# A change to a kernel

A Trainium2 kernel in raw Bass. Each change is traced through the code before it is run; then its result is given, and at the end why.

## The inputs

From the reference program:

~~~python
kernel_name = 'mk_conv_attn_hybrid_d2_conv_nchw256_fb07f7'
~~~

The reference program's inputs, by name, type and shape:

~~~text
x: float32 [2, 256, 48, 48]
L0_conv_q_w: float32 [512, 256]
L0_conv_k_w: float32 [512, 256]
L0_conv_v_w: float32 [512, 256]
L0_conv_out_w: float32 [256, 512]
L0_conv_lambda_q1: float32 [8, 32]
L0_conv_lambda_k1: float32 [8, 32]
L0_conv_lambda_q2: float32 [8, 32]
L0_conv_lambda_k2: float32 [8, 32]
L0_conv_rms_scale: float32 [1, 1, 64]
L1_attn_qkv_w: float32 [256, 768]
L1_attn_qkv_b: float32 [768]
L1_attn_o_w: float32 [256, 256]
L1_attn_o_b: float32 [256]
L1_attn_ffn_w1: float32 [256, 1024]
L1_attn_ffn_b1: float32 [1024]
L1_attn_ffn_w2: float32 [1024, 256]
L1_attn_ffn_b2: float32 [256]
L1_attn_rq_w: float32 [256, 256]
L1_attn_rq_b: float32 [256]
L1_attn_rk_w: float32 [256, 256]
L1_attn_rk_b: float32 [256]
L1_attn_rv_w: float32 [256, 256]
L1_attn_rv_b: float32 [256]
L1_attn_ro_w: float32 [256, 256]
L1_attn_ro_b: float32 [256]
L1_attn_cg_w: float32 [512, 256]
L1_attn_cg_b: float32 [256]
L1_attn_ln1_g: float32 [256]
L1_attn_ln1_b: float32 [256]
L1_attn_ln2_g: float32 [256]
L1_attn_ln2_b: float32 [256]
L1_attn_ln3_g: float32 [256]
L1_attn_ln3_b: float32 [256]
L1_ffn_attention_mask: float32 [8, 1, 1, 4096]
L1_ffn_wr: float32 [256, 1]
L1_ffn_br: float32 [1]
L1_ffn_w1: float32 [256, 1024]
L1_ffn_b1: float32 [1024]
L1_ffn_w2: float32 [1024, 256]
L1_ffn_b2: float32 [256]
~~~

## The kernel

This version passes the check below. Parts that the changes do not touch are left out, as marked.

~~~python
import math
from contextlib import ExitStack
import concourse.bass as bass
from concourse import mybir
F32 = mybir.dt.float32
F32R = mybir.dt.float32r
BF16 = mybir.dt.bfloat16
ALU = mybir.AluOpType
ACT = mybir.ActivationFunctionType
AX = mybir.AxisListType
P = 128
B = 2
C = 256
KC = C // P
N = 48 * 48
T = 384
NC = N // T
SUB = T // P
NT = N // P
H0 = 8
HD = 32
VD = 2 * HD
# ... lines 23 to 28 left out
    def __init__(self, eng, sem, base=0):
        self.eng, self.sem, self.base, self.n = eng, sem, base, 0
    def link(self, ins, pad=None):
# ... lines 32 to 36 left out
def tools(nc, ctx, tag):
    def sb(name, shape, dt=F32):
        return ctx.enter_context(nc.sbuf_tensor(f"{tag}_{name}", shape, dt))
    def ps(name, shape):
        return ctx.enter_context(nc.psum_tensor(f"{tag}_{name}", shape, F32))
    used = []
    def sem(name):
        used.append(ctx.enter_context(nc.semaphore(f"{tag}_{name}")))
        return used[-1]
# ... lines 46 to 53 left out
def norm_and_project(nc, x, wqk, wv, gmat, qk_hi, qk_lo, v_rows):
    MQK = 4 * C // P
    QB, VB = 4, 3
    with ExitStack() as ctx:
        sb, ps, sem = tools(nc, ctx, "proj")
# ... lines 59 to 74 left out
        hi = [sb(f"hi{i}", [P, MQK, T], F32R) for i in range(2)]
        lo = [sb(f"lo{i}", [P, MQK, T], F32R) for i in range(2)]
# ... lines 77 to 196 left out
def differential_attention(nc, qk_hi, qk_lo, v_rows, lambdas, ident, fold, o_rows):
    PARTS = 3
# ... lines 199 to 201 left out
    BANKS = 3
    PBUF = 6
    LOADS = 2 * 2 * PARTS + 1
# ... lines 205 to 207 left out
    SCALE = HD ** -0.5
    on_dve = [g for g in range(STEPS) if g % 4 == 3]
    on_pool = [g for g in range(STEPS) if g not in on_dve]
    ND, NPOOL = len(on_dve) - 1, len(on_pool) - 1
    with ExitStack() as ctx:
        sb, ps, sem = tools(nc, ctx, "diff")
        ks = [[sb(f"ks{i}{j}", [ROWS + 1, N], F32R) for j in range(2)] for i in range(2)]
        qs = [[sb(f"qs{i}{j}", [ROWS + 1, N], F32R) for j in range(2)] for i in range(2)]
        vs = [sb(f"vs{i}", [P, NT, 2, VD]) for i in range(2)]
        q_now = sb("q_now", [ROWS, 2, T], F32R)
        probs = [sb(f"probs{i}", [P, 2 * T]) for i in range(PBUF)]
# ... lines 219 to 222 left out
        maxes = sb("maxes", [P, 2 * SUB, NC])
        neg_max = sb("neg_max", [P, 2 * SUB])
        out_sb = sb("out", [P, T])
        recip = sb("recip", [P, T])
        normed = sb("normed", [P, T])
# ... lines 228 to 237 left out
        scores = [ps(f"scores{i}", [P, 512]) for i in range(BANKS)]
        max_ps = [ps(f"max{i}", [P, 512]) for i in range(BANKS)]
        out_ps = ps("out_ps", [P, 512])
        misc = ps("misc", [P, 512])
        s_const, s_ones, s_lam, s_lamexp, s_lamready = (sem(n) for n in (
            "const", "ones", "lam_step", "lam_exp", "lam_ready"))
        s_ld = [sem(f"loaded{i}") for i in range(2)]
        s_vs, s_qnow = sem("values_ready"), sem("q_now_ready")
        s_st, s_exp, s_pv, s_accp, s_accd = (sem(n) for n in (
            "scores_mm", "exp_done", "pv_mm", "sum_pool_done", "sum_dve_done"))
        s_mx, s_red, s_neg, s_rows, s_row = (sem(n) for n in (
            "max_mm", "max_taken", "neg_max_ready", "rows_mm", "rows_placed"))
        s_oev, s_l, s_rec, s_norm, s_comb, s_cout, s_st_o = (sem(n) for n in (
            "out_taken", "sums_mm", "recip_done", "normed_ready", "combined_mm", "combined_taken", "stored"))
# ... lines 252 to 255 left out
        def units_at(g):
            return list(range(sum(per_step[:g]), sum(per_step[:g + 1])))
        with nc.Block() as block:
            @block.sync
            def _(sp):
# ... lines 261 to 285 left out
            def _(pe):
# ... lines 287 to 293 left out
                def score_step(par, q, c, g):
                    if g == 0:
                        pe.wait_ge(s_row, q * 2 + 2)
                    for j in range(2):
                        pe.wait_ge(s_exp, (q * STEPS + g) * 2 + j + 1)
                        pe.matmul(scores[(2 * g + j) % BANKS][:, 0:T], ks[par][j][:, g * P:(g + 1) * P],
                                  qs[par][j][:, bass.ds(c * T, T)], start=True, stop=True).then_inc(s_st, 1)
                def max_unit(par, q1, u):
                    j, s, k = u // (SUB * NC), u // NC % SUB, u % NC
                    if u % (SUB * NC) == 0:
                        pe.wait_ge(s_qnow, q1 * 2 + j + 1)
                    pe.wait_ge(s_red, q1 * UNITS + u + 1)
                    pe.matmul(max_ps[u % BANKS][:, 0:T], q_now[:, j, s * P:(s + 1) * P],
                              ks[par][j][0:ROWS, k * T:(k + 1) * T], start=True, stop=True).then_inc(s_mx, 1)
                def pv_step(par, q, g, n=None):
                    if g == 0 and n is not None:
                        pe.wait_ge(s_vs, n + 1)
                    if g == 0:
                        pe.wait_ge(s_oev, q)
                    pe.wait_ge(s_exp, (q * STEPS + g) * 2 + 2 + BANKS)
                    for j in range(2):
                        mm = pe.matmul(out_ps[64 * j:64 * j + VD, 0:T], vs[par][:, g, j, :],
                                       probs[g % PBUF][:, j * T:(j + 1) * T], start=g == 0, stop=g == STEPS - 1,
                                       tile_position=(0, 64 * j))
                    mm.then_inc(s_pv, 1)
                def rows(q1, first=False):
                    if not first:
                        pe.wait_ge(s_cout, q1 - 1)
                    pe.wait_ge(s_neg, q1 + 1)
                    for j in range(2):
                        for s in range(SUB):
                            mm = pe.matmul(misc[32 * j:32 * j + 1, s * P:(s + 1) * P],
                                           neg_max[:, j * SUB + s:j * SUB + s + 1], ident_sb[:],
                                           start=True, stop=True, tile_position=(0, 32 * j))
                    mm.then_inc(s_rows, 1)
                def sums(q):
                    pe.wait_ge(s_row, q * 2 + 4)
                    pe.wait_ge(s_accp, (q + 2) * NPOOL)
                    pe.wait_ge(s_accd, (q + 2) * ND)
                    for j in range(2):
                        for k, part in enumerate((sum_pool, sum_dve)):
                            mm = pe.matmul(misc[64 * j:64 * j + VD, 0:T], ones[:],
                                           part[:, j * T:(j + 1) * T], start=k == 0, stop=k == 1,
                                           tile_position=(0, 64 * j))
                    mm.then_inc(s_l, 1)
# ... lines 339 to 341 left out
                def slot(par, q, c, next_par, n=None):
                    for g in range(STEPS):
                        units = units_at(g)
# ... lines 345 to 376 left out
            def _(act):
# ... lines 378 to 389 left out
                def take_out(q):
                    act.wait_ge(s_norm, q + 1)
                    act.wait_ge(s_pv, (q + 1) * STEPS + PBUF)
                    act.activation(out_sb[:], out_ps[:, 0:T], ACT.Copy).then_inc(s_oev, 1)
# ... lines 394 to 400 left out
                def slot(par, q, next_par, c1, n_prev, c_prev):
                    for g in range(STEPS):
# ... lines 403 to 408 left out
                        lap = 1 if g >= PBUF else 0
# ... lines 410 to 445 left out
            def _(dve):
# ... lines 447 to 469 left out
                def max_unit(q1, u):
                    dve.wait_ge(s_mx, (q1 + 1) * UNITS + u + 1)
                    dve.tensor_reduce(maxes[:, u // NC:u // NC + 1, u % NC], max_ps[u % BANKS][:, 0:T], AX.X,
                                      ALU.max).then_inc(s_red, 1)
                def negate(q1):
                    dve.wait_ge(s_rows, q1)
                    dve.wait_ge(s_red, q1 * UNITS + UNITS + BANKS)
                    dve.tensor_reduce(neg_max[:], maxes[:], AX.X, ALU.max, negate=True).then_inc(s_neg, 1)
                def add_up(q, g):
# ... lines 479 to 483 left out
                    acc = probs[on_dve[0] % PBUF] if i == 1 else run_dve
                    to = sum_dve if i == ND else run_dve
                    dve.tensor_tensor(to[:], acc[:], probs[g % PBUF][:], ALU.add).then_inc(s_accd, 1)
                def invert(q, s):
                    if s == 0:
                        dve.wait_ge(s_l, q + 1)
                        dve.wait_ge(s_norm, q + 1)
                    dve.reciprocal(recip[:, s * P:(s + 1) * P], misc[:, s * P:(s + 1) * P]).then_inc(s_rec, 1)
                def normalise(q):
                    dve.wait_ge(s_oev, q + 1)
                    dve.wait_ge(s_rec, (q + 1) * SUB)
                    dve.tensor_tensor(normed[:], out_sb[:], recip[:], ALU.mult).then_inc(s_norm, 1)
# ... lines 496 to 531 left out
            def _(pool):
                pool.sem_inc(s_accp, 2 * NPOOL)
                pool.memset(sum_pool[:], 1.0).then_inc(s_ones, 1)
                def slot(q):
                    for i, g in enumerate(on_pool):
                        if i == 0:
                            continue
                        pool.wait_ge(s_exp, (q * STEPS + g) * 2 + 2 + BANKS)
                        pool.wait_ge(s_accp, (q + 1) * NPOOL + i - 1)
                        acc = probs[on_pool[0] % PBUF] if i == 1 else run_pool
                        to = sum_pool if i == NPOOL else run_pool
                        pool.tensor_tensor(to[:], acc[:], probs[g % PBUF][:], ALU.add).then_inc(s_accp, 1)
# ... lines 544 to 547 left out
def head_norm_and_layer1_inputs(nc, a, o_rows, t_rows, a_t, qk_hi, qk_lo, v_rows):
    MO = 2 * C // P
    MQK = 2 * C // P
    with ExitStack() as ctx:
        sb, ps, sem = tools(nc, ctx, "mid")
# ... lines 553 to 575 left out
        hi = [sb(f"hi{i}", [P, MQK, T], F32R) for i in L]
        lo = [sb(f"lo{i}", [P, MQK, T], F32R) for i in L]
# ... lines 578 to 580 left out
        s_ld = [sem(f"loaded{i}") for i in L]
# ... lines 582 to 589 left out
        with nc.Block() as block:
            @block.sync
            def _(sp):
                for i in L:
                    sp.sem_inc(s_st_t[i], 1)
                    sp.sem_inc(s_st_q[i], 1)
                    sp.sem_inc(s_st_v[i], 1)
                for dst, src in ((wo, a["out_w"]), (wqk, a["wqk1"]), (wv, a["wv1"]), (qk_bias, a["qk_bias1"]),
                                 (to_heads, a["to_heads"]), (from_heads, a["from_heads"]),
                                 (mean_mat, a["mean_mat"]), (gain, a["rms_scale"])):
                    sp.dma_start(dst[:], src).then_inc(s_w, 16)
                sp.dma_start(v_bias[:], a["v_bias1"].partition_broadcast(P)).then_inc(s_w, 16)
                with sp.Fori(0, NC) as c:
                    cols = bass.ds(c * T, T)
                    for i in L:
                        sp.wait_ge(s_t, nth(c, i))
                        for h in range(2):
                            sp.dma_start(o_in[i][h * VD:(h + 1) * VD, :, :],
                                         o_rows[:, bass.ds(1 + i * H0 + h, MO, step=2), cols]
                                         ).then_inc(s_ld[i], 16)
                        sp.dma_start(x_in[i][:], a["x"][i].rearrange("(k p) n -> p k n", p=P)[:, :, cols]
                                     ).then_inc(s_ld[i], 16)
# ... lines 612 to 617 left out
                    for i in L:
                        sp.wait_ge(s_lo, nth(c, i) * MQK)
                        sp.dma_start(qk_hi[i].rearrange("(m p) n -> p m n", p=P)[:, :, cols],
                                     hi[i][:].bitcast(F32)).then_inc(s_st_q[i], 16)
                        sp.dma_start(qk_lo[i].rearrange("(m p) n -> p m n", p=P)[:, :, cols],
                                     lo[i][:].bitcast(F32)).then_inc(s_st_q[i], 16)
# ... lines 624 to 632 left out
            def _(pe):
# ... lines 634 to 682 left out
            def _(act):
                act.wait_ge(s_eps, 1)
                act.wait_ge(s_w, 16 * 9)
                with act.Fori(0, NC) as c:
                    for i in L:
                        act.wait_ge(s_ld[i], (c + 1) * 48)
# ... lines 689 to 699 left out
                    for i in L:
                        act.wait_ge(s_st_q[i], c * 32 + 1)
                        for m in range(MQK):
                            act.wait_ge(s_qk, nth(c, i) * MQK - (MQK - 1) + m)
                            act.activation(hi[i][:, m, :], bank[i][m][:, 0:T], ACT.Identity,
                                           bias=qk_bias[:, m:m + 1]).then_inc(s_hi, 1)
            @block.vector
            def _(dve):
                dve.sem_inc(s_t, B)
                dve.sem_inc(s_vout, B)
                dve.memset(eps[:], LN_EPS).then_inc(s_eps, 1)
                dve.wait_ge(s_w, 16 * 9)
                dve.tensor_scalar(gain[:], gain[:], 1.0 - LAMBDA_INIT, None, ALU.mult).then_inc(s_gain, 1)
                dve.wait_ge(s_gain, 1)
                with dve.Fori(0, NC) as c:
                    for i in L:
                        dve.wait_ge(s_hstd, nth(c, i))
                        dve.reciprocal(h_rstd[i][:], h_std[i][:]).then_inc(s_hrstd, 1)
                    for i in L:
                        dve.wait_ge(s_bc, nth(c, i))
                        for m in range(MO):
                            ins = dve.scalar_tensor_tensor(out=o_norm[i][:, m, :], in0=o_in[i][:, m, :],
                                                           scalar=gain[:, 0:1], in1=bank[i][m][:, 0:T],
                                                           op0=ALU.mult, op1=ALU.mult)
                        ins.then_inc(s_onorm, 1)
                    for i in L:
                        dve.wait_ge(s_y, nth(c, i))
                        dve.wait_ge(s_st_t[i], c * 32 + 1)
                        for k in range(KC):
                            ins = dve.tensor_tensor(t[i][:, k, :], x_in[i][:, k, :], bank[i][k][:, 0:T], ALU.add)
# ... lines 730 to 733 left out
                            ins = dve.tensor_tensor(dev[i][:, k, :], t[i][:, k, :], bank[i][2][:, 0:T], ALU.subtract)
                        ins.then_inc(s_dev, 1)
                    for i in L:
                        dve.wait_ge(s_std, nth(c, i))
                        dve.reciprocal(rstd[i][:], std[i][:]).then_inc(s_rstd, 1)
                        dve.wait_ge(s_rstd, nth(c, i))
                        for k in range(KC):
                            ins = dve.tensor_tensor(ln[i][:, k, :], dev[i][:, k, :], rstd[i][:], ALU.mult)
                        ins.then_inc(s_ln, 1)
                    for i in L:
                        for m in range(MQK):
                            dve.wait_ge(s_hi, nth(c, i) * MQK - (MQK - 1) + m)
                            dve.scalar_tensor_tensor(out=lo[i][:, m, :], in0=bank[i][m][:, 0:T],
                                                     scalar=qk_bias[:, m:m + 1], in1=hi[i][:, m, :].bitcast(F32),
                                                     op0=ALU.add, op1=ALU.subtract).then_inc(s_lo, 1)
                    for i in L:
                        dve.wait_ge(s_v, nth(c, i))
                        dve.wait_ge(s_st_v[i], c * 16 + 1)
                        for s in range(SUB):
                            ins = dve.tensor_tensor(v_out[i][:, s, :], bank[i][s][:, 0:C], v_bias[:], ALU.add)
                        ins.then_inc(s_vout, 1)
# ... lines 755 to 786 stand in the diff
        normed = [sb(f"normed{i}", [P, T]) for i in range(2)]
        ones = sb("ones", [P, DH])
        ident_sb = sb("ident", [P, P])
# ... lines 790 to 801 stand in the diff
        s_oev, s_l, s_rec, s_norm = (sem(n) for n in ("out_taken", "sums_mm", "recip_done", "normed_ready"))
        s_store = [sem(f"stored{i}") for i in range(2)]
        with nc.Block() as block:
            @block.sync
            def _(sp):
# ... lines 807 to 839 stand in the diff
                pe.sem_inc(s_rows, 1)
# ... lines 841 to 996 stand in the diff
                for s in range(SUB):
                    ins = pool.affine_select(out=mask_q[:, s, :], in_=mask_q[:, s, :], compare_op=ALU.is_ge,
                                             fill=MASKED, base=s * P, pattern=[[-1, T]], channel_multiplier=1)
                ins.then_inc(s_mask, 1)
                for s in range(SUB):
# ... lines 1002 to 1016 stand in the diff
    LNS = 3
    WEIGHTS = 24
    with ExitStack() as ctx:
        sb, ps, sem = tools(nc, ctx, "rec")
        L = range(B)
        w = {n: sb(n, [P, KC, C]) for n in ("o_w", "rq_w", "rk_w", "rv_w", "ro_w")}
        w["cg_w"] = sb("cg_w", [P, 2 * KC, C])
        w["ffn_w1"] = sb("ffn_w1", [P, KC, 4 * C])
        w["ffn_w2"] = sb("ffn_w2", [P, FF, C])
        cols = {n: sb(n, [P, KC]) for n in ("o_b", "rq_b", "rk_b", "ro_b", "cg_b", "ffn_b2", "ln1_g", "ln1_b",
                                            "ln2_g", "ln2_b", "ln3_g", "ln3_b")}
        cols["ffn_b1"] = sb("ffn_b1", [P, FF])
        rv_bias = sb("rv_bias", [P, C])
        mean_mat = sb("mean_mat", [P, P])
        ident = sb("ident", [P, P])
        half_cg_b = sb("half_cg_b", [P, KC])
        eps = sb("eps", [P, 1])
        tri = sb("tri", [P, 2 * T])
        gain = [cols["ln1_g"], cols["ln2_g"], cols["ln3_g"]]
        bias = [cols["ln1_b"], cols["ln2_b"], cols["ln3_b"]]
# ... lines 1037 to 1039 left out
        res, par, dev, sq, nm, dn, seq, mrg, t2 = (per_lane(n, [P, KC, T]) for n in (
            "res", "par", "dev", "sq", "nm", "dn", "seq", "mrg", "t2"))
# ... lines 1042 to 1046 left out
        at = [[sb(f"at{i}{k}", [P, 2 * T]) for k in range(2)] for i in L]
        state = per_lane("state", [P, KC, P])
        bank = [[ps(f"bank{i}{k}", [P, 512]) for k in range(4)] for i in L]
        s_w, s_set = sem("weights"), sem("set_up")
        s_ld = [sem(f"loaded{i}") for i in L]
        s_st = [sem(f"stored{i}") for i in L]
# ... lines 1053 to 1057 left out
        (s_a, s_at, s_oe, s_upd, s_num, s_den, s_state, s_rden, s_rec, s_ro, s_gate, s_th, s_diff, s_gated, s_mrg,
# ... lines 1059 to 1067 left out
        def project(pe, to, weight, src, tiles, m):
            for k in range(tiles):
                mm = pe.matmul(to[:, 0:T], weight[:, k, m * P:(m + 1) * P], src(k), start=k == 0, stop=k == tiles - 1)
            return mm
        with nc.Block() as block:
            @block.sync
            def _(sp):
                for i in L:
                    sp.sem_inc(s_st[i], 1)
                loads = [(w[n], a[n]) for n in w] + [(cols[n], a[n]) for n in cols] + [
                    (mean_mat, a["mean_mat"]), (ident, a["ident"])]
                assert len(loads) + 1 == WEIGHTS
                for dst, src in loads:
                    sp.dma_start(dst[:], src).then_inc(s_w, 16)
                sp.dma_start(rv_bias[:], a["rv_b"].partition_broadcast(P)).then_inc(s_w, 16)
                with sp.Fori(0, NC) as c:
                    at_c = bass.ds(c * T, T)
                    for i in L:
                        sp.wait_ge(s_t2, nth(c, i))
                        for dst, src in ((o, o_t), (x, a_t), (t, t_t)):
                            sp.dma_start(dst[i][:], src[i].rearrange("(k p) n -> p k n", p=P)[:, :, at_c]
                                         ).then_inc(s_ld[i], 16)
                    for i in L:
                        sp.wait_ge(s_t2, nth(c + 1, i))
                        sp.dma_start(t2_t[i].rearrange("(k p) n -> p k n", p=P)[:, :, at_c], t2[i][:]
                                     ).then_inc(s_st[i], 16)
                for i in L:
                    sp.wait_ge(s_st[i], NC * 16 + 1)
            @block.tensor
            def _(pe):
# ... lines 1098 to 1113 left out
                with pe.Fori(0, NC) as c:
                    for i in L:
                        pe.wait_ge(s_ld[i], (c + 1) * 48)
# ... lines 1117 to 1143 left out
                    for h in range(HN):
                        half, base = h // 2, DH * (h % 2)
                        rows = slice(base, base + DH)
# ... lines 1147 to 1174 left out
                    for i in L:
                        pe.wait_ge(s_rec, nth(c, i))
# ... lines 1177 to 1202 left out
            def _(act):
                act.wait_ge(s_w, 16 * WEIGHTS)
                act.wait_ge(s_set, 6)
                act.sem_inc(s_num, B)
                act.activation(half_cg_b[:], cols["cg_b"][:], ACT.Copy, scale=0.5).then_inc(s_cgb, 1)
# ... lines 1208 to 1221 left out
                with act.Fori(0, NC) as c:
# ... lines 1223 to 1229 left out
                    for i in L:
                        act.wait_ge(s_zmin, nth(c, i))
                        act.activation(fm[i][:], hid[i][:, 4:8, :], ACT.Exp).then_inc(s_zexp, 1)
# ... lines 1233 to 1259 left out
            def _(dve):
# ... lines 1261 to 1354 left out
            def _(pool):
# ... lines 1356 to 1360 left out
def routed_ffn(nc, a, t_t, logits, base_t, delta_t):
    FF = 4 * C // P
    WEIGHTS = 7
    with ExitStack() as ctx:
        sb, ps, sem = tools(nc, ctx, "ffn")
# ... lines 1366 to 1378 left out
        row = [sb(f"row{i}", [1, T]) for i in L]
        bank = [[ps(f"bank{i}{k}", [P, 512]) for k in range(4)] for i in L]
        s_w, s_set = sem("weights"), sem("set_up")
        s_ld = [sem(f"loaded{i}") for i in L]
        s_st = [sem(f"stored{i}") for i in L]
        (s_mean, s_dev, s_sq, s_var, s_std, s_rstd, s_x, s_logit, s_row, s_base, s_h, s_gelu, s_f, s_delta) = (
            sem(n) for n in ("mean_mm", "dev_ready", "dev_squared", "var_mm", "std_ready", "rstd_ready", "x_ready",
                             "logit_mm", "row_ready", "base_ready", "hidden_mm", "hidden_ready", "ffn_mm",
                             "delta_ready"))
        with nc.Block() as block:
            @block.sync
            def _(sp):
# ... lines 1391 to 1414 left out
            def _(pe):
# ... lines 1416 to 1454 left out
            def _(act):
# ... lines 1456 to 1482 left out
            def _(dve):
# ... lines 1484 to 1504 left out
def select_and_merge(nc, logits, factors, ident, base_t, delta_t, out):
    KEPT = N // 2 - 1
    with ExitStack() as ctx:
        sb, ps, sem = tools(nc, ctx, "pick")
        L = range(B)
        row = [sb(f"row{i}", [P, N]) for i in L]
# ... lines 1511 to 1517 left out
        before = sb("before", [P, P])
# ... lines 1519 to 1527 left out
        s_ld, s_in = [sem(f"loaded{i}") for i in L], [sem(f"tokens_loaded{i}") for i in L]
# ... lines 1529 to 1612 left out
    qk_hi = nc.dram_tensor("qk_hi", (B, 4 * C, N), F32).ap()
    qk_lo = nc.dram_tensor("qk_lo", (B, 4 * C, N), F32).ap()
    v_rows = nc.dram_tensor("v_rows", (B * N, 2 * C), F32).ap()
# ... lines 1616 to 1690 left out
~~~

## The check

Each version is built for the chip and then run in the instruction-level simulator with its race detector on. The run must end, and the outputs must be finite and agree with the reference within bounds. A version can fail by a data race, a semaphore race, a deadlock, NaN or inf, wrong values, a read of memory that it has not written, or a refusal by the build. The simulator fills memory that was never written with NaN and refuses most reads of bytes that still belong to an earlier tile. The race detector takes semaphore waits and drains, with what follows from them, as order. Queue order serves between TensorE's matmuls and transposes, except in the row-tile case below; on another engine it does not order a compute instruction's write after an earlier compute instruction's read, whatever the distance. It also counts as data races, when nothing orders them, two engines on one PSUM bank and 32-partition quadrant, reads included; two matmuls from different row tiles of one tiling mode into one bank and quadrant; and two Pool instructions in which different Q7 cores both read or both write the same 16 partitions, the cores being counted from each operand's start partition. A wait on an engine's compute instruction covers its earlier compute instructions. Most reads of SBUF or PSUM bytes last written under another tensor's name are refused, padding included.

## Change 1, to the kernel above

~~~diff
--- before.py
+++ after.py
@@ -755,32 +755,61 @@
 def causal_attention(nc, qk_hi, qk_lo, v_rows, ident, o_t):
     HN, DH = 4, C // 4
     PAIRS = HN // 2
+    BANKS = 3
     PBUF = 6
-    LOADS = 2 * 6 + 1
+    KV_LOADS, Q_LOADS = 7, 6
     SCALE = DH ** -0.5
     MASKED = -3e38
-    steps = [SUB * (c + 1) for c in range(NC)]
-    first = [sum(steps[:c]) for c in range(NC + 1)]
-    units = [[(j, s, list(range(k, min(k + 2, c + 1)))) for j in range(2) for s in range(SUB)
-              for k in range(0, c + 1, 2)] for c in range(NC)]
-    ufirst = [sum(len(u) for u in units[:c]) for c in range(NC + 1)]
-    adds = [n - 1 for n in steps]
-    afirst = [sum(adds[:c]) for c in range(NC + 1)]
-    at_step = [(c, g) for c in range(NC) for g in range(steps[c])]
-    def units_at(c, g):
-        n = len(units[c + 1])
-        return [u for u in range(n) if u * steps[c] // n == g]
+    assert B == 2 and PAIRS == 2
+    SLOTS = PAIRS * NC
+    steps = [SUB * (z % NC + 1) for z in range(SLOTS)]
+    first = [sum(steps[:z]) for z in range(SLOTS + 1)]
+    at_step = [(z, g) for z in range(SLOTS) for g in range(steps[z])]
+    LAP = first[SLOTS]
+    units = [[(j, s, k) for j in range(2) for s in range(SUB) for k in range(z % NC + 1)] for z in range(SLOTS)]
+    ufirst = [sum(len(u) for u in units[:z]) for z in range(SLOTS + 1)]
+    ULAP = ufirst[SLOTS]
+    afirst = [sum(n - 1 for n in steps[:z]) for z in range(SLOTS + 1)]
+    ALAP = afirst[SLOTS]
+    PIECES = (0, 2), (2, NC)
+    plan = [([], [], []) for _ in range(LAP)]
+    pair_steps, ahead = first[NC], len(units[0]) + len(units[1])
+    for z in range(SLOTS):
+        par, c = divmod(z, NC)
+        n = ufirst[NC] - ahead
+        for u in range(len(units[z])):
+            k = ufirst[z] - par * ufirst[NC] + u
+            if c < 2:
+                at = (par - 1) * pair_steps + first[NC - 1] + k * (steps[NC - 1] - 2) // ahead
+            else:
+                at = par * pair_steps + (k - ahead) * (first[NC - 1] - 1) // n
+            lap = 1 if at < 0 else 0
+            plan[at % LAP][0].append((lap, z, u))
+        plan[at % LAP][1].append((lap, z))
+        plan[(at + 1) % LAP][2].append((lap, z))
+        assert at + 1 < first[z]
+    def sums_step(z):
+        return 0 if z % NC < 2 else 2
+    def thirds_at(z, g):
+        s = g - sums_step(z) - 1
+        last = steps[z] - sums_step(z) - 2
+        return [k for k in range(SUB) if min(k, last) == s]
+    sums_at = [first[z] + sums_step(z) for z in range(1, SLOTS)] + [LAP]
+    def rows_before(z):
+        return sum(len(plan[at][2]) for at in range(min(sums_at[z] + 1, LAP)))
+    def sums_before(at):
+        return sum(1 for x in sums_at if x < at)
     with ExitStack() as ctx:
         sb, ps, sem = tools(nc, ctx, "causal")
-        ka = [sb(f"ka{j}", [P, N], F32R) for j in range(2)]
-        kb = [sb(f"kb{j}", [DH + 1, N], F32R) for j in range(2)]
+        ka = [[sb(f"ka{i}{j}", [P, N], F32R) for j in range(2)] for i in range(2)]
+        kb = [[sb(f"kb{i}{j}", [DH + 1, N], F32R) for j in range(2)] for i in range(2)]
         qa = [sb(f"qa{j}", [P, N], F32R) for j in range(2)]
         qb = [sb(f"qb{j}", [DH + 1, N], F32R) for j in range(2)]
-        vs = sb("vs", [P, NT, 2, DH])
+        vs = [sb(f"vs{i}", [P, NT, 2, DH]) for i in range(2)]
         probs = [sb(f"probs{i}", [P, 2 * T]) for i in range(PBUF)]
         run_sum = sb("run_sum", [P, 2 * T])
         row_sum = sb("row_sum", [P, 2 * T])
-        maxes = sb("maxes", [P, 2 * SUB, 3])
+        maxes = [sb(f"maxes{i}", [P, 2 * SUB, NC]) for i in range(2)]
         neg_max = sb("neg_max", [P, 2 * SUB])
         out_sb = sb("out", [P, T])
         recip = sb("recip", [P, T])
@@ -790,12 +819,13 @@
         ident_bf = sb("ident_bf", [P, P], BF16)
         mask_q = sb("mask_q", [P, SUB, T], BF16)
         mask_k = sb("mask_k", [P, SUB, T], BF16)
-        scores = [ps(f"scores{i}", [P, 2, 512]) for i in range(2)]
-        max_ps = ps("max", [P, 2, 512])
+        scores = [ps(f"scores{i}", [P, 512]) for i in range(BANKS)]
+        max_ps = [ps(f"max{i}", [P, 512]) for i in range(BANKS)]
         out_ps = ps("out_ps", [P, 512])
         misc = ps("misc", [P, 512])
         s_const, s_ones, s_zero, s_mask = sem("const"), sem("ones"), sem("mask_zeroed"), sem("masks_ready")
-        s_ld = [sem(f"loaded{c}") for c in range(NC)]
+        s_kv = [[sem(f"keys_loaded{i}{k}") for k in range(2)] for i in range(2)]
+        s_q = [sem(f"queries_loaded{c}") for c in range(NC)]
         s_st, s_exp, s_pv, s_acc = (sem(n) for n in ("scores_mm", "exp_done", "pv_mm", "row_sum_done"))
         s_mx, s_red, s_neg, s_rows, s_row = (sem(n) for n in (
             "max_mm", "max_taken", "neg_max_ready", "rows_mm", "rows_placed"))
@@ -807,33 +837,56 @@
                 for i in range(2):
                     sp.sem_inc(s_store[i], 1)
                 sp.dma_start(ident_sb[:], ident).then_inc(s_const, 16)
-                parts = qk_hi, qk_lo
-                hi, lo = (x.rearrange("b (x h j d) n -> (b x h) j d n", x=2, h=PAIRS, j=2) for x in parts)
-                with sp.Fori(0, B) as b:
-                    with sp.Fori(0, PAIRS) as h:
-                        it = b * PAIRS + h
-                        sp.wait_ge(s_pv, it * first[NC] + PBUF)
+                hi, lo = (x.rearrange("b (x h j d) n -> (b x h) j d n", x=2, h=PAIRS, j=2)
+                          for x in (qk_hi, qk_lo))
+                def load_queries(b, par, c):
+                    cols = slice(c * T, (c + 1) * T)
+                    for j in range(2):
+                        for dst, row, src in ((qa, 0, hi), (qa, DH, hi), (qb, 0, lo)):
+                            sp.dma_start(dst[j][row:row + DH, cols].bitcast(F32),
+                                         src[b * 2 * PAIRS + par, j, :, cols]).then_inc(s_q[c], 16)
+                def load_keys(b, par, piece):
+                    start, end = PIECES[piece]
+                    cols = slice(start * T, end * T)
+                    for j in range(2):
+                        for dst, row, src in ((ka, 0, hi), (ka, DH, lo), (kb, 0, hi)):
+                            sp.dma_start(dst[par][j][row:row + DH, cols].bitcast(F32),
+                                         src[b * 2 * PAIRS + PAIRS + par, j, :, cols]).then_inc(s_kv[par][piece], 16)
+                    sp.dma_start(vs[par][:, start * SUB:end * SUB, :, :].rearrange("p t j d -> p t (j d)"),
+                                 v_rows.rearrange("b (t p) c -> p (b t) c", p=P)[
+                                     :, b * NT + start * SUB:b * NT + end * SUB,
+                                     par * 2 * DH:(par + 1) * 2 * DH]).then_inc(s_kv[par][piece], 16)
+                def store(b, z):
+                    par, c = divmod(z, NC)
+                    sp.wait_ge(s_norm, b * SLOTS + z + 2)
+                    sp.dma_start(o_t[b][par * P:(par + 1) * P, c * T:(c + 1) * T],
+                                 normed[z % 2][:]).then_inc(s_store[z % 2], 16)
+                for c in range(2):
+                    load_queries(0, 0, c)
+                load_keys(0, 0, 0)
+                load_keys(0, 0, 1)
+                for c in range(2, NC):
+                    load_queries(0, 0, c)
+                for b in range(B):
+                    for par in range(PAIRS):
+                        nb, npar = (b, 1) if par == 0 else ((b + 1) % B, 0)
+                        sp.wait_ge(s_pv, b * LAP + first[par * NC] + PBUF)
+                        for piece in range(2):
+                            load_keys(nb, npar, piece)
                         for c in range(NC):
-                            cols = slice(c * T, (c + 1) * T)
-                            for j in range(2):
-                                q = [x[bass.ds(b * 2 * PAIRS + h, 1), j, :, cols].rearrange("a d n -> (a d) n")
-                                     for x in (hi, lo)]
-                                k = [x[bass.ds(b * 2 * PAIRS + PAIRS + h, 1), j, :, cols].rearrange("a d n -> (a d) n")
-                                     for x in (hi, lo)]
-                                for dst, row, src in ((ka, 0, k[0]), (ka, DH, k[1]), (kb, 0, k[0]),
-                                                      (qa, 0, q[0]), (qa, DH, q[0]), (qb, 0, q[1])):
-                                    sp.dma_start(dst[j][row:row + DH, cols].bitcast(F32), src).then_inc(s_ld[c], 16)
-                            sp.dma_start(vs[:, c * SUB:(c + 1) * SUB, :, :].rearrange("p t j d -> p t (j d)"),
-                                         v_rows.rearrange("b (t p) c -> p (b t) c", p=P)[
-                                             :, bass.ds(b * NT + c * SUB, SUB), bass.ds(h * 2 * DH, 2 * DH)]
-                                         ).then_inc(s_ld[c], 16)
-                        for c in range(NC):
-                            sp.wait_ge(s_norm, it * NC + c + 2)
-                            sp.dma_start(o_t.rearrange("b (h p) n -> p (b h) n", p=P)[
-                                :, bass.ds(it, 1), c * T:(c + 1) * T].rearrange("p a n -> p (a n)"),
-                                normed[c % 2][:]).then_inc(s_store[c % 2], 16)
+                            z = par * NC + c
+                            sp.wait_ge(s_pv, b * LAP + first[z + 1] + PBUF)
+                            load_queries(nb, npar, c)
+                            if c > 0:
+                                store(b, z - 1)
+                        store(b, par * NC + NC - 1)
                 for i in range(2):
-                    sp.wait_ge(s_store[i], B * PAIRS * NC // 2 * 16 + 1)
+                    sp.wait_ge(s_store[i], B * SLOTS // 2 * 16 + 1)
+                for piece in range(2):
+                    sp.wait_ge(s_kv[0][piece], (B + 1) * KV_LOADS * 16)
+                    sp.wait_ge(s_kv[1][piece], B * KV_LOADS * 16)
+                for c in range(NC):
+                    sp.wait_ge(s_q[c], (B * PAIRS + 1) * Q_LOADS * 16)
             @block.tensor
             def _(pe):
                 pe.sem_inc(s_pv, PBUF)
@@ -841,156 +894,179 @@
                 pe.wait_ge(s_const, 16)
                 pe.wait_ge(s_ones, 2)
                 pe.wait_ge(s_mask, 3)
-                def score_step(it, c, g):
+                def score_step(b, z, g):
+                    par, c = divmod(z, NC)
                     if g == 0:
-                        pe.wait_ge(s_row, (it * NC + c + 1) * 2)
-                    pe.wait_ge(s_exp, it * first[NC] + max(first[c] + g + 1, 2))
+                        pe.wait_ge(s_row, (b * SLOTS + z + 1) * 2 + 1)
                     cols, keys = slice(c * T, (c + 1) * T), slice(g * P, (g + 1) * P)
                     diagonal = g - SUB * c
                     for j in range(2):
-                        to = scores[(first[c] + g) % 2][:, j, 0:T]
-                        pe.matmul(to, ka[j][:, keys], qa[j][:, cols], start=True, stop=False)
-                        mm = pe.matmul(to, kb[j][:, keys], qb[j][:, cols], start=False, stop=diagonal < 0)
+                        at = (first[z] + g) * 2 + j
+                        pe.wait_ge(s_exp, b * 2 * LAP + at + 1)
+                        to = scores[at % BANKS][:, 0:T]
+                        pe.matmul(to, ka[par][j][:, keys], qa[j][:, cols], start=True, stop=False)
+                        mm = pe.matmul(to, kb[par][j][:, keys], qb[j][:, cols], start=False, stop=diagonal < 0)
                         if diagonal >= 0:
                             mm = pe.matmul(to, ident_bf[:], mask_k[:, diagonal, :], start=False, stop=True)
-                    mm.then_inc(s_st, 1)
-                def max_unit(it, c, u):
+                        mm.then_inc(s_st, 1)
+                def max_unit(b, z, u):
+                    par, c = divmod(z, NC)
                     if u == 0:
-                        pe.wait_ge(s_ld[c], (it + 1) * LOADS * 16)
-                    pe.wait_ge(s_red, it * ufirst[NC] + ufirst[c] + u + 1)
-                    j, s, chunks = units[c][u]
+                        pe.wait_ge(s_q[c], (b * PAIRS + par + 1) * Q_LOADS * 16)
+                        pe.wait_ge(s_kv[par][0 if c < PIECES[0][1] else 1], (b + 1) * KV_LOADS * 16)
+                    j, s, k = units[z][u]
+                    at = ufirst[z] + u
+                    pe.wait_ge(s_red, b * ULAP + at + 1)
                     queries = slice(c * T + s * P, c * T + (s + 1) * P)
-                    for k, at in enumerate(chunks):
-                        to, keys = max_ps[:, k, 0:T], slice(at * T, (at + 1) * T)
-                        pe.matmul(to, qa[j][:, queries], ka[j][:, keys], start=True, stop=False)
-                        mm = pe.matmul(to, qb[j][0:DH, queries], kb[j][0:DH, keys], start=False, stop=at < c)
-                        if at == c:
-                            mm = pe.matmul(to, ident_bf[:], mask_q[:, s, :], start=False, stop=True)
+                    to, keys = max_ps[at % BANKS][:, 0:T], slice(k * T, (k + 1) * T)
+                    pe.matmul(to, qa[j][:, queries], ka[par][j][:, keys], start=True, stop=False)
+                    mm = pe.matmul(to, qb[j][0:DH, queries], kb[par][j][0:DH, keys], start=False, stop=k < c)
+                    if k == c:
+                        mm = pe.matmul(to, ident_bf[:], mask_q[:, s, :], start=False, stop=True)
                     mm.then_inc(s_mx, 1)
-                def pv_step(it, c, g):
+                def pv_step(b, z, g):
                     if g == 0:
-                        pe.wait_ge(s_oev, it * NC + c + 1)
-                    pe.wait_ge(s_exp, it * first[NC] + first[c] + g + 3)
+                        pe.wait_ge(s_oev, b * SLOTS + z + 1)
+                    pe.wait_ge(s_exp, (b * LAP + first[z] + g) * 2 + 2 + BANKS)
                     for j in range(2):
-                        mm = pe.matmul(out_ps[DH * j:DH * (j + 1), 0:T], vs[:, g, j, :],
-                                       probs[(first[c] + g) % PBUF][:, j * T:(j + 1) * T],
-                                       start=g == 0, stop=g == steps[c] - 1, tile_position=(0, DH * j))
+                        mm = pe.matmul(out_ps[DH * j:DH * (j + 1), 0:T], vs[z // NC][:, g, j, :],
+                                       probs[(first[z] + g) % PBUF][:, j * T:(j + 1) * T],
+                                       start=g == 0, stop=g == steps[z] - 1, tile_position=(0, DH * j))
                     mm.then_inc(s_pv, 1)
-                def rows(it, c):
-                    pe.wait_ge(s_rec, it * NC + max(c - 1, 0) + 1)
-                    pe.wait_ge(s_neg, it * NC + c + 1)
+                def rows(b, z, sums_done):
+                    pe.wait_ge(s_rec, sums_done * SUB + SUB)
+                    pe.wait_ge(s_row, (b * SLOTS + z) * 2 + 1)
+                    pe.wait_ge(s_neg, b * SLOTS + z + 1)
                     for j in range(2):
                         for s in range(SUB):
                             mm = pe.matmul(misc[32 * j:32 * j + 1, s * P:(s + 1) * P],
                                            neg_max[:, j * SUB + s:j * SUB + s + 1], ident_sb[:],
                                            start=True, stop=True, tile_position=(0, 32 * j))
                     mm.then_inc(s_rows, 1)
-                def sums(it, c):
-                    if c < NC - 1:
-                        pe.wait_ge(s_row, (it * NC + c + 2) * 2)
-                    else:
-                        pe.wait_ge(s_rec, it * NC + c + 1)
-                    pe.wait_ge(s_acc, it * afirst[NC] + afirst[c + 1] + 1)
+                def sums(b, z):
+                    pe.wait_ge(s_row, (b * SLOTS + 2 + rows_before(z)) * 2 + 1)
+                    pe.wait_ge(s_rec, (b * SLOTS + z) * SUB + SUB)
+                    pe.wait_ge(s_acc, (b + 1) * ALAP + afirst[z + 1])
                     for j in range(2):
                         mm = pe.matmul(misc[DH * j:DH * (j + 1), 0:T], ones[:], row_sum[:, j * T:(j + 1) * T],
                                        start=True, stop=True, tile_position=(0, DH * j))
                     mm.then_inc(s_l, 1)
-                with pe.Fori(0, B * PAIRS) as it:
-                    for u in range(len(units[0])):
-                        max_unit(it, 0, u)
-                    rows(it, 0)
-                    for c in range(NC):
-                        for g in range(steps[c]):
-                            score_step(it, c, g)
-                            if c + 1 < NC:
-                                for u in units_at(c, g):
-                                    max_unit(it, c + 1, u)
-                            if g > 0:
-                                pv_step(it, c, g - 1)
-                            if c > 0 and g == 2:
-                                sums(it, c - 1)
-                        pv_step(it, c, steps[c] - 1)
-                        if c + 1 < NC:
-                            rows(it, c + 1)
-                    sums(it, NC - 1)
+                for z in range(2):
+                    for u in range(len(units[z])):
+                        max_unit(0, z, u)
+                    rows(0, z, 0)
+                with pe.Fori(0, B) as b:
+                    for at, (z, g) in enumerate(at_step):
+                        todo, _, made = plan[at]
+                        n = 1 if len(todo) > 2 else 0
+                        for lap, uz, u in todo[:n]:
+                            max_unit(b + lap, uz, u)
+                        score_step(b, z, g)
+                        for lap, uz, u in todo[n:n + 1]:
+                            max_unit(b + lap, uz, u)
+                        if g > 0:
+                            pv_step(b, z, g - 1)
+                        for lap, uz, u in todo[n + 1:]:
+                            max_unit(b + lap, uz, u)
+                        for lap, rz in made:
+                            rows(b + lap, rz, b * SLOTS + sums_before(at))
+                        if z > 0 and g == sums_step(z):
+                            sums(b, z - 1)
+                        if g == steps[z] - 1:
+                            pv_step(b, z, g)
+                    sums(b, SLOTS - 1)
             @block.scalar
             def _(act):
-                act.sem_inc(s_exp, 2)
+                act.sem_inc(s_exp, BANKS)
                 act.sem_inc(s_oev, 1)
-                def place_row(it, c):
-                    act.wait_ge(s_rows, it * NC + c + 2)
+                act.sem_inc(s_row, 1)
+                def place_row(b, z):
+                    c = z % NC
+                    act.wait_ge(s_rows, b * SLOTS + z + 2)
                     act.activation(qb[1][DH:DH + 1, c * T:(c + 1) * T], misc[32:33, 0:T], ACT.Copy).then_inc(s_row, 1)
-                with act.Fori(0, B * PAIRS) as it:
-                    place_row(it, 0)
-                    for c in range(NC):
-                        for g in range(steps[c]):
-                            at = first[c] + g
-                            act.wait_ge(s_st, it * first[NC] + at + 1)
-                            act.wait_ge(s_pv, it * first[NC] + max(at + 1, PBUF))
-                            if at >= PBUF:
-                                bc, bg = at_step[at - PBUF]
-                                act.wait_ge(s_acc, it * afirst[NC] + afirst[bc] + max(bg, 1) + 1)
-                            elif at == 0:
-                                act.wait_ge(s_acc, it * afirst[NC] + 1)
-                            act.activation(probs[at % PBUF][:].rearrange("p (j n) -> p j n", j=2),
-                                           scores[at % 2][:, :, 0:T], ACT.Exp, scale=SCALE).then_inc(s_exp, 1)
-                        act.wait_ge(s_norm, it * NC + c + 1)
-                        act.wait_ge(s_pv, it * first[NC] + first[c + 1] + PBUF)
-                        act.activation(out_sb[:], out_ps[:, 0:T], ACT.Copy).then_inc(s_oev, 1)
-                        if c + 1 < NC:
-                            place_row(it, c + 1)
+                def take_out(b, z):
+                    act.wait_ge(s_norm, b * SLOTS + z + 1)
+                    act.wait_ge(s_pv, b * LAP + first[z + 1] + PBUF)
+                    act.activation(out_sb[:], out_ps[:, 0:T], ACT.Copy).then_inc(s_oev, 1)
+                for z in range(2):
+                    place_row(0, z)
+                with act.Fori(0, B) as b:
+                    for at, (z, g) in enumerate(at_step):
+                        act.wait_ge(s_pv, b * LAP + at + 1)
+                        bz, bg = at_step[at - PBUF]
+                        act.wait_ge(s_acc, (b + (1 if at >= PBUF else 0)) * ALAP + afirst[bz] + max(bg, 1))
+                        for j in range(2):
+                            act.wait_ge(s_st, (b * LAP + at) * 2 + j + 1)
+                            act.activation(probs[at % PBUF][:, j * T:(j + 1) * T],
+                                           scores[(2 * at + j) % BANKS][:, 0:T], ACT.Exp, scale=SCALE
+                                           ).then_inc(s_exp, 1)
+                        if g == 0 and z > 0:
+                            take_out(b, z - 1)
+                        for lap, rz in plan[at][2]:
+                            place_row(b + lap, rz)
+                    take_out(b, SLOTS - 1)
             @block.vector
             def _(dve):
-                dve.sem_inc(s_red, 1)
-                dve.sem_inc(s_rec, 1)
+                dve.sem_inc(s_red, BANKS)
+                dve.sem_inc(s_rec, SUB)
                 dve.sem_inc(s_norm, 1)
-                for j in range(2):
-                    ins = dve.memset(kb[j][DH:DH + 1, :].bitcast(F32), 1.0)
+                for par in range(2):
+                    for j in range(2):
+                        ins = dve.memset(kb[par][j][DH:DH + 1, :].bitcast(F32), 1.0)
                 ins.then_inc(s_ones, 1)
                 dve.memset(ones[:], 1.0).then_inc(s_ones, 1)
                 dve.wait_ge(s_const, 16)
                 dve.tensor_copy(ident_bf[:], ident_sb[:]).then_inc(s_mask, 1)
-                def max_unit(it, c, u):
-                    j, s, chunks = units[c][u]
-                    dve.wait_ge(s_mx, it * ufirst[NC] + ufirst[c] + u + 1)
-                    k = chunks[0] // 2
-                    dve.tensor_reduce(maxes[:, j * SUB + s:j * SUB + s + 1, k], max_ps[:, 0:len(chunks), 0:T],
-                                      AX.XY, ALU.max).then_inc(s_red, 1)
-                def negate(it, c):
-                    dve.wait_ge(s_rows, it * NC + c + 1)
-                    dve.wait_ge(s_red, it * ufirst[NC] + ufirst[c + 1] + 1)
-                    dve.tensor_reduce(neg_max[:], maxes[:, :, 0:c // 2 + 1], AX.X, ALU.max,
+                def max_unit(b, z, u):
+                    j, s, k = units[z][u]
+                    at = ufirst[z] + u
+                    dve.wait_ge(s_mx, b * ULAP + at + 1)
+                    dve.tensor_reduce(maxes[z % 2][:, j * SUB + s:j * SUB + s + 1, k], max_ps[at % BANKS][:, 0:T],
+                                      AX.X, ALU.max).then_inc(s_red, 1)
+                def negate(b, z):
+                    dve.wait_ge(s_rows, b * SLOTS + z + 1)
+                    dve.wait_ge(s_red, b * ULAP + ufirst[z + 1] + BANKS)
+                    dve.tensor_reduce(neg_max[:], maxes[z % 2][:, :, 0:z % NC + 1], AX.X, ALU.max,
                                       negate=True).then_inc(s_neg, 1)
-                def place_row(it, c):
-                    dve.wait_ge(s_rows, it * NC + c + 2)
+                def place_row(b, z):
+                    c = z % NC
+                    dve.wait_ge(s_rows, b * SLOTS + z + 2)
                     dve.tensor_copy(qb[0][DH:DH + 1, c * T:(c + 1) * T], misc[0:1, 0:T]).then_inc(s_row, 1)
-                def normalise(it, c):
-                    dve.wait_ge(s_l, it * NC + c + 1)
-                    dve.wait_ge(s_norm, it * NC + c + 1)
-                    dve.reciprocal(recip[:], misc[:, 0:T]).then_inc(s_rec, 1)
-                    dve.wait_ge(s_oev, it * NC + c + 2)
-                    dve.wait_ge(s_store[c % 2], (it * (NC // 2) + c // 2) * 16 + 1)
-                    dve.wait_ge(s_rec, it * NC + c + 2)
-                    dve.tensor_tensor(normed[c % 2][:], out_sb[:], recip[:], ALU.mult).then_inc(s_norm, 1)
-                with dve.Fori(0, B * PAIRS) as it:
-                    for u in range(len(units[0])):
-                        max_unit(it, 0, u)
-                    negate(it, 0)
-                    place_row(it, 0)
-                    for c in range(NC):
-                        for g in range(steps[c]):
-                            if c + 1 < NC:
-                                for u in units_at(c, g):
-                                    max_unit(it, c + 1, u)
-                            if c > 0 and g == 2:
-                                normalise(it, c - 1)
-                        if c + 1 < NC:
-                            negate(it, c + 1)
-                            place_row(it, c + 1)
-                    normalise(it, NC - 1)
+                def invert(b, z, s):
+                    if s == 0:
+                        dve.wait_ge(s_l, b * SLOTS + z + 1)
+                        dve.wait_ge(s_norm, b * SLOTS + z + 1)
+                    dve.reciprocal(recip[:, s * P:(s + 1) * P], misc[:, s * P:(s + 1) * P]).then_inc(s_rec, 1)
+                def normalise(b, z):
+                    dve.wait_ge(s_oev, b * SLOTS + z + 2)
+                    dve.wait_ge(s_store[z % 2], (b * (SLOTS // 2) + z // 2) * 16 + 1)
+                    dve.wait_ge(s_rec, (b * SLOTS + z + 1) * SUB + SUB)
+                    dve.tensor_tensor(normed[z % 2][:], out_sb[:], recip[:], ALU.mult).then_inc(s_norm, 1)
+                for z in range(2):
+                    for u in range(len(units[z])):
+                        max_unit(0, z, u)
+                    negate(0, z)
+                    place_row(0, z)
+                with dve.Fori(0, B) as b:
+                    for at, (z, g) in enumerate(at_step):
+                        todo, complete, made = plan[at]
+                        for lap, uz, u in todo:
+                            max_unit(b + lap, uz, u)
+                        for lap, cz in complete:
+                            negate(b + lap, cz)
+                        if z > 0:
+                            for s in thirds_at(z, g):
+                                invert(b, z - 1, s)
+                            if SUB - 1 in thirds_at(z, g):
+                                normalise(b, z - 1)
+                        for lap, rz in made:
+                            place_row(b + lap, rz)
+                    for s in range(SUB):
+                        invert(b, SLOTS - 1, s)
+                    normalise(b, SLOTS - 1)
             @block.gpsimd
             def _(pool):
-                pool.sem_inc(s_acc, 1)
+                pool.sem_inc(s_acc, ALAP)
                 pool.memset(mask_q[:], 0.0).then_inc(s_zero, 1)
                 pool.memset(mask_k[:], 0.0).then_inc(s_zero, 1)
                 pool.wait_ge(s_zero, 2)
@@ -1002,15 +1078,15 @@
                     ins = pool.affine_select(out=mask_k[:, s, :], in_=mask_k[:, s, :], compare_op=ALU.is_ge,
                                              fill=MASKED, base=-s * P, pattern=[[1, T]], channel_multiplier=-1)
                 ins.then_inc(s_mask, 1)
-                with pool.Fori(0, B * PAIRS) as it:
-                    for c in range(NC):
-                        for g in range(1, steps[c]):
-                            at = first[c] + g
-                            pool.wait_ge(s_exp, it * first[NC] + at + 3)
-                            pool.wait_ge(s_acc, it * afirst[NC] + afirst[c] + g)
-                            acc = probs[(at - 1) % PBUF] if g == 1 else run_sum
-                            to = row_sum if g == steps[c] - 1 else run_sum
-                            pool.tensor_tensor(to[:], acc[:], probs[at % PBUF][:], ALU.add).then_inc(s_acc, 1)
+                with pool.Fori(0, B) as b:
+                    for at, (z, g) in enumerate(at_step):
+                        if g == 0:
+                            continue
+                        pool.wait_ge(s_exp, (b * LAP + at) * 2 + 2 + BANKS)
+                        pool.wait_ge(s_acc, (b + 1) * ALAP + afirst[z] + g - 1)
+                        acc = probs[(at - 1) % PBUF] if g == 1 else run_sum
+                        to = row_sum if g == steps[z] - 1 else run_sum
+                        pool.tensor_tensor(to[:], acc[:], probs[at % PBUF][:], ALU.add).then_inc(s_acc, 1)
 def recurrence_gate_and_ffn(nc, a, o_t, a_t, t_t, t2_t):
     HN, DH = 4, C // 4
     FF = 4 * C // P
~~~

### Trace

1. Hunks in order.
 - Constants: 12 slots of (pair, chunk), `plan`, `thirds_at`, `sums_at`; `ka/kb/vs/maxes` doubled.
 - PSUM: `scores` and `max_ps` become three one-bank tensors each. `s_ld` becomes `s_kv[par][piece]` and `s_q[c]`.
 - sync: unrolled over b, next pair's keys loaded early, stores one slot late.
 - PE: half-step scores, one chunk per max unit, `rows(b, z, sums_done)`, `sums`.
 - ACT: two exps per step, `take_out` moved into the next slot.
 - DVE: `invert` in thirds, `normalise`, `negate` and `place_row` by plan.
 - Pool: `s_acc` starts at `ALAP`, flat loop.

2. Numbers. NC=6, so steps are 3,6,9,12,15,18, 63 a pair; LAP=126. Units are 6..36, 126 a pair, ULAP=252, `ahead`=18, n=108. Adds are 57 a pair, ALAP=114. Rings: 252%3=0 for both bank rings, 126%6=0 for probs, 12%2=0 for normed and maxes. No index shifts at the `Fori` boundary.

3. Space. ka and kb take 73,728 B, qa and qb 36,864, vs 18,432, probs 18,432, the two sums 6,144, the rest about 12 KB: about 162 KiB, well below 208. PSUM is 3+3+1+1 = 8 banks, exactly full.

4. Plan by hand. c=2: k-18 reaches 17, at=6, row at 7, before step 9. c=3: 41 gives 16, row 17<18. c=4: 71 gives 28, row 29<30. c=5: 107 gives 43, row 44<45. The next pair's c=0: k=5 gives 45+4=49, row 50; c=1: k=17 gives 60, row 61<63. For par 0 the values are -14 and -3, lap 1, so row steps are 113 and 124. The assert holds. First units of the following chunk fall at 7, 17, 29, so no todo list mixes two slots ahead of a `negate`.

5. Loads. `max_unit` waits `s_q[c] >= (2b+par+1)*96`. Slot 6, b=0 needs 192: the initial load plus the one after `s_pv >= first[1]+6`, far before step 45. Next-lap slot 0 needs 288, loaded after slot 6's PV near step 66, used at 108. For b+lap=2 it needs 480, and five loads exist. Keys: `s_kv[0]` gets three loads and `s_kv[1]` two, matching the waits. Overwriting ka[0] needs `s_pv>=69`, when slots 0..5 have finished scores, max units and PV. Each slot waits its piece at u=0, so no later load can stand in for an earlier one.

6. Does a row copy into qb race with an old score? Slot 6 writes row 64 at step 50 after `s_rows`, and PE's slot-0 scores precede that matmul; the wait covers them. Query DMAs into qb write only partitions 0:64. Closed.

7. `s_row` has increments from both ACT and DVE; could a count be met by the wrong pair? ACT adds 1 first. `rows(z)` waits `2z+1`, all copies of earlier rows, before issuing the next rows. Nobody can copy row z before that. Thus 3, 5, 7 are exact; score waits for z=0 (3) come after PE has already passed 3. `sums` for z=5 sits at 63, `rows_before`=6 (7,17,29,44,50,61), wait 8*2+1=17, exactly rows 0..7. For z=11 it is 14*2+1=29, also exact.

8. Can rows and inverts lock each other? `rows` waits `s_rec` for all three thirds of previous sums, while DVE's `place_row` waits `s_rows`. A row step strictly between the sums and the last third would hang. Sums at 3, thirds 4,5,6, row 7. Sums 11: 12..14; 20: 21..23; 32: 33..35. Sums 47: 48,49,50, row 50: DVE performs the last third and `normalise` before `place_row` at that step. Its normalise needs `take_out(4)`, ACT step 45. Sums 63: 64 and 65 (two thirds); 66: 67..69, row 70. Sums 110: 111..113, row 113, same order. `rows` precedes sums on the same step, as the strict `x < at` counts. No cycle.

9. PSUM rings. Score half index i waits `s_exp >= i+1` with 3 initial, so exp i-3 is finished. Max unit i waits `s_red >= i+1`, the same arithmetic. ACT waits `s_st` per half, DVE `s_mx` per unit. Misc: the Trainium skill's PSUM page makes any two engines on one bank and quadrant a collision, reads included. ACT copies partition 32 and DVE partition 0, different quadrants; inverts follow sums, which wait for both copies, and the next rows wait for all thirds. out_ps: `take_out(z-1)` waits the last PV, and PV g=0 waits `s_oev >= z+1`.

10. probs reuse. At at=6, ACT waits `s_pv>=7` (PV 0) and `s_acc>=114+1`, the add that reads step 0. At at=0, b=0: index -6 gives (11,12), wait 97+12=109<=114. At at=5: 114. For b=1 those values with factor 1 name the previous lap's adds. `at_step[at-PBUF]` with at=125 is step 119, fine.

11. Pool. Each add waits all earlier adds, `(b+1)*114+afirst[z]+g-1`, so run_sum is ordered. row_sum of slot 6 is rewritten at step 65 after exp 65; that follows PE's score 65, which follows sums(5) at 63. `sums` waits the exact last add. Closed.

12. maxes: the write for z+2 waits an `s_mx` that PE raises after `rows(z)`, which waited `s_neg` of the negate that read it. neg_max: `negate` waits `s_rows >= z+1`, rows(z-1) finished. recip: invert s=0 waits `s_norm >= z+1`. out_sb: `take_out(z)` waits the previous normalise.

13. Stores. `normalise(z)` waits the store of z-2, which sync issues after slot z-1's PV, earlier than normalise(z) in slot z+1. At the pair change store(5) waits norm(5) at step 65, and work up to there needs only loads already issued. Final waits: 193 per store, 336/224 keys, 480 queries, all reachable. Loop end: take_out(11) needs norm(10), done in slot 11; sums(11), inverts and normalise follow, then b+1 step 0 has no take_out. Balanced.

14. Values: indices `b*4+par` and `b*4+2+par` match the old layout, vs columns par*128 too; maxes reads only the z%6+1 written columns. The riskiest access is the misc rewrite by `rows` at steps 50 and 113, closed by `s_rec >= sums_done*SUB+SUB` with the last third placed ahead of `place_row`. Every count examined agrees, so a pass is forecast.

Verdict before the run: it passes the check (chance of passing: 88 in 100).

### Result

The version passed the check.

## Why change 1 passed

A near version deadlocked:

~~~text
DeadlockException: Deadlock detected!
simulate(): machine quiescent with 9 timeline(s) still parked — deadlock:
  Core 0: DVE waits for PE, PE waits for DVE.
  The program has branches, so an instruction said to be still to come may never run.
  Core 0: DVE is stuck at I-14726 (TensorCopy, kernel.py:1034): causal_rows_mm (Sem195) is 3 and must be >= 4. PE I-8554 (Matmult, kernel.py:942) would add 1, but comes 7 instructions after I-8545, where PE is stuck; 11 more instructions would add to it.
[cut]
~~~

From that version to this one:

~~~diff
--- before.py
+++ after.py
@@ -790,5 +790,5 @@
         assert at + 1 < first[z]
     def sums_step(z):
-        return min(2, z % NC * 2)
+        return 0 if z % NC < 2 else 2
     def thirds_at(z, g):
         s = g - sums_step(z) - 1
@@ -1055,6 +1055,4 @@
                         for lap, cz in complete:
                             negate(b + lap, cz)
-                        for lap, rz in made:
-                            place_row(b + lap, rz)
                         if z > 0:
                             for s in thirds_at(z, g):
@@ -1062,4 +1060,6 @@
                             if SUB - 1 in thirds_at(z, g):
                                 normalise(b, z - 1)
+                        for lap, rz in made:
+                            place_row(b + lap, rz)
                     for s in range(SUB):
                         invert(b, SLOTS - 1, s)
~~~

The weakest place is the cycle over `misc`. PE's `rows` waits `pe.wait_ge(s_rec, sums_done * SUB + SUB)`, so it needs all three thirds of every earlier `sums`. DVE's `place_row` waits for those same `rows` matmuls. The last third must therefore stand before `place_row` in DVE's program. This rule comes from the code's waits.

In the near version `min(2, z % NC * 2)` gives 2 for z=1. Its sums fall at step 5 and its thirds at 6, 7 and 8, while the row of slot 2 is due at step 7. PE then needs `s_rec` 6. DVE has done one third (3+1=4) and stands in `place_row(0, 2)`, which needs `s_rows` 4 and sees 3, as the message says. PE's stuck wait is likely the `s_rec` one; the message does not name its semaphore.

Now `return 0 if z % NC < 2 else 2` puts those sums at step 3 and the thirds at 4, 5 and 6. Slots 5 and 11 keep sums at 47 and 110, with last thirds at 50 and 113, the very steps of the next rows. There `place_row` after `invert` and `normalise` breaks the cycle. The new `sums_step` with the old order would hang at step 50 (not run).

On a chip. No chip run of this version is shown, and a pass in the simulator leaves that open.

The trace in hindsight. The forecast was right. Step 8 decided it: it listed sums, thirds and row steps, stated that a row step strictly between the sums and the last third would hang, and found the coincidences at 50 and 113 that the DVE order resolves. The near version is that case, with row step 7 between sums 5 and last third 8. The pass settles, for the simulator, the doubts about the shared `s_row` counts (step 7), the probs ring (step 10) and the final waits (step 13). No step rested on left-out lines.

To carry over. When work is spread over a static step plan and two engines hand one PSUM bank back and forth, list for every slot the step of each wait and of its increment. Where both fall on one step, compare the order inside that step on each engine.
